# A change to a kernel

A Trainium2 kernel in Tile. Each change is traced through the code before it is run; then its result is given, and at the end why.

## The inputs

From the reference program:

~~~python
kernel_name = 'mk_conv_seq_d2_conv_nchw256_46142e'
def setup_inputs(seed: int = 0):
    np.random.seed(seed)
    _w = jnp.asarray
    def _rec_inputs():
        import jax
        import jax.numpy as jnp
        _gk = jax.random.key(seed)
        x = 7.22e-05 + 1 * jax.random.normal(jax.random.fold_in(_gk, 1), (8, 256, 64, 64), jnp.float32)
        return x
    x = _rec_inputs()
    def _L0_conv_setup():
        import jax, jax.numpy as jnp
        import numpy as np
        B, C, H, W = (8, 256, 64, 64)
        HEADS = 8
        R = 4
        EPS = 1e-06
        key = jax.random.key(seed)
        ks = jax.random.split(key, 6)
        s = lambda k, shape: jax.random.normal(k, shape, jnp.float32) * 0.02
        return {'x': jax.random.normal(ks[0], (B, C, H, W), jnp.float32), 'w_q': s(ks[1], (C, C)), 'w_kv': s(ks[2], (2 * C, C)), 'w_sr': s(ks[3], (C, C, R, R)), 'norm_g': jnp.ones((C,), jnp.float32), 'norm_b': jnp.zeros((C,), jnp.float32), 'w_out': s(ks[4], (C, C)), 'gamma_s': jnp.ones((1,), jnp.float32)}
    _L0_conv_all = _L0_conv_setup()
    _L0_conv_in = {k: v for k, v in _L0_conv_all.items() if k in ('w_q', 'w_kv', 'w_sr', 'norm_g', 'norm_b', 'w_out', 'gamma_s', )}
    del _L0_conv_all
    def _L1_conv_setup():
        import jax, jax.numpy as jnp
        import numpy as np
        DIM = 8
        ATT_EPS = 1e-15
        BN_EPS = 1e-06
        def _relu_linear_att(ms, H, W):
            B = ms.shape[0]
            d = DIM
            qkv = ms.reshape(B, -1, 3 * d, H * W).transpose(0, 1, 3, 2)
            q = jax.nn.relu(qkv[..., :d])
            k = jax.nn.relu(qkv[..., d:2 * d])
            v = qkv[..., 2 * d:]
            v = jnp.pad(v, ((0, 0), (0, 0), (0, 0), (0, 1)), constant_values=1.0)
            kv = jnp.einsum('bhnd,bhne->bhde', k, v)
            out = jnp.einsum('bhnd,bhde->bhne', q, kv)
            out = out[..., :-1] / (out[..., -1:] + ATT_EPS)
            return out.transpose(0, 1, 3, 2).reshape(B, -1, H, W)
        key = jax.random.key(seed)
        ks = jax.random.split(key, 6)
        B, C, H, W = (8, 256, 64, 64)
        td = 256
        return {'x': jax.random.normal(ks[0], (B, C, H, W), jnp.float32), 'w_qkv': jax.random.normal(ks[1], (3 * td, C), jnp.float32) * 0.05, 'w_dw': jax.random.normal(ks[2], (3 * td, 1, 5, 5), jnp.float32) * 0.05, 'w_pw': jax.random.normal(ks[3], (96, 8, 8), jnp.float32) * 0.05, 'w_proj': jax.random.normal(ks[4], (C, 2 * td), jnp.float32) * 0.05, 'bn_gamma': jnp.ones((C,), jnp.float32), 'bn_beta': jnp.zeros((C,), jnp.float32), 'bn_mean': jnp.zeros((C,), jnp.float32), 'bn_var': jnp.ones((C,), jnp.float32)}
    _L1_conv_all = _L1_conv_setup()
    _L1_conv_in = {k: v for k, v in _L1_conv_all.items() if k in ('w_qkv', 'w_dw', 'w_pw', 'w_proj', 'bn_gamma', 'bn_beta', 'bn_mean', 'bn_var', )}
    del _L1_conv_all
    return {
        "x": x,
        "L0_conv_w_q": _L0_conv_in["w_q"],
        "L0_conv_w_kv": _L0_conv_in["w_kv"],
        "L0_conv_w_sr": _L0_conv_in["w_sr"],
        "L0_conv_norm_g": _L0_conv_in["norm_g"],
        "L0_conv_norm_b": _L0_conv_in["norm_b"],
        "L0_conv_w_out": _L0_conv_in["w_out"],
        "L0_conv_gamma_s": _L0_conv_in["gamma_s"],
        "L1_conv_w_qkv": _L1_conv_in["w_qkv"],
        "L1_conv_w_dw": _L1_conv_in["w_dw"],
        "L1_conv_w_pw": _L1_conv_in["w_pw"],
        "L1_conv_w_proj": _L1_conv_in["w_proj"],
        "L1_conv_bn_gamma": _L1_conv_in["bn_gamma"],
        "L1_conv_bn_beta": _L1_conv_in["bn_beta"],
        "L1_conv_bn_mean": _L1_conv_in["bn_mean"],
        "L1_conv_bn_var": _L1_conv_in["bn_var"],
    }
~~~

## The kernel

This version passes the check below. Parts that the changes do not touch are left out, as marked.

~~~python
from contextlib import ExitStack
from types import SimpleNamespace
import concourse.bass as bass
import concourse.tile as tile
from concourse import mybir
from concourse._compat import with_exitstack
from concourse.masks import make_identity
F32 = mybir.dt.float32
AF = mybir.ActivationFunctionType
ALU = mybir.AluOpType
AX = mybir.AxisListType
P = 128
C = 256
HH = WW = 64
HW = HH * WW
R = 4
NB = HH // R
NB2 = 2 * NB
NK = NB * NB
HEADS = 8
D0 = C // HEADS
D1 = 8
NH = P // D1
KS = 5
QB = 512
NG = HW // QB
LN_EPS = 1e-6
BN_EPS = 1e-6
ATT_EPS = 1e-15
E_BUFS = 12
SUM_MAX = 1e17
INVERSE_MAX = 1e25
PW = WW + KS - 1
RS = 16
NS = HH // RS
BR = QB // WW
PE_TAPS = 6
# ... lines 38 to 54 left out
):
    nc = tc.nc
    B = x.shape[0]
    const = ctx.enter_context(tc.tile_pool(name="g_const", bufs=1))
    xpool = ctx.enter_context(tc.tile_pool(name="g_xpool", bufs=2))
    one = ctx.enter_context(tc.tile_pool(name="g_one", bufs=1))
    two = ctx.enter_context(tc.tile_pool(name="g_two", bufs=2))
    psum = ctx.enter_context(tc.tile_pool(name="g_psum", bufs=1, space=bass.MemoryType.PSUM))
    def bank(name):
        return psum.tile([P, 512], F32, tag="mm", name=name, bufs=4)
    def load_x(b):
        xt = xpool.tile([P, 2, HW], F32, tag="x", name=f"x_g")
        src = x[b].rearrange("(c p) n -> p c n", p=P)
        for i in range(4):
            n = HW // 4
            nc.sync.dma_start(xt[:, :, i * n : (i + 1) * n], src[:, :, i * n : (i + 1) * n])
        return xt
    def load(src, name):
        t = const.tile(list(src.shape), F32, tag=name, name=name)
        nc.sync.dma_start(t, src)
        return t
    wsr = const.tile([P, 2, R * R, C], F32, tag="wsr", name="wsr")
# ... lines 77 to 88 left out
    ident = const.tile([P, P], F32, tag="ident", name="ident")
    make_identity(nc, ident)
    mean_w = const.tile([P, P], F32, tag="mean_w", name="mean_w")
    nc.vector.memset(mean_w, 1.0 / C)
    mhalf = const.tile([P, 2], F32, tag="mhalf", name="mhalf")
    nc.vector.memset(mhalf, -0.5)
    wbd = const.tile([P, 6, P], F32, tag="wbd", name="wbd")
# ... lines 96 to 104 left out
    wtap = const.tile([P, 2, PE_TAPS, P], F32, tag="wtap", name="wtap")
# ... lines 106 to 108 left out
    bn = const.tile([P, 3, 2], F32, tag="bn", name="bn")
# ... lines 110 to 115 left out
    def steps(todo):
        for _ in todo:
            pass
    def keys_values(b, xt, kk, vv):
        taps_x = xt.rearrange("p c (i r j s) -> p c i r j s", r=R, s=R, j=WW // R)
        xr = two.tile([P, 2, NK], F32, tag="e", name=f"xr_g", bufs=4)
# ... lines 122 to 143 left out
        sq = two.tile([P, 2, NK], F32, tag="e", name=f"sq_g", bufs=4)
# ... lines 145 to 157 left out
        rstd = two.tile([P, 2, 2], F32, tag="rstd", name=f"rstd_g")
        nc.vector.tensor_scalar_add(rstd[:, 0], var[:, 0:2], LN_EPS)
        nc.gpsimd.tensor_tensor(rstd[:, 1], rstd[:, 0], mhalf, ALU.pow)
        wide = two.tile([P, 2, P], F32, tag="e", name=f"wide_g", bufs=4)
# ... lines 162 to 189 left out
    def layer0(b, xt):
        kk = one.tile([P, 2, NK], F32, tag="kk", name=f"kk_g")
        vv = one.tile([P, 2, C], F32, tag="vv", name=f"vv_g")
        yield from keys_values(b, xt, kk, vv)
        def queries(g, c):
# ... lines 195 to 203 left out
            qs = two.tile([P, QB], F32, tag="q", name=f"q_g_{g}_{c}")
            nc.scalar.mul(qs, ps, D0**-0.5)
            return qs
        def scores(w):
# ... lines 208 to 210 left out
            sc = psum.tile([P, 2, NK], F32, tag="sc", name=f"sc_{u}", bufs=2)
# ... lines 212 to 216 left out
            nmax = two.tile([P, 2], F32, tag="nmax", name=f"nmax_{u}")
            nc.vector.tensor_reduce(nmax, sc, AX.X, ALU.max, negate=True)
            w["e"] = two.tile([P, 2, NK], F32, tag="e", name=f"e_{u}", bufs=4)
# ... lines 220 to 227 left out
        def turned(w):
            u = "_".join(map(str, w["at"]))
            pt = bank(f"et_g_{u}").rearrange("p (k j n) -> p k j n", k=2, j=2)
            for kc in range(2):
                for j in range(2):
                    nc.tensor.transpose(pt[:, kc, j], w["e"][:, j, kc * P : (kc + 1) * P], ident)
            w["et"] = two.tile([P, 2, 2, P], F32, tag="et", name=f"et_g_{u}", bufs=3)
            nc.scalar.copy(w["et"], pt)
        def valued(w):
            g, c, h, bp = w["at"]
            if h == bp == 0:
                w["group"]["av"] = psum.tile([P, 4, 4, D0], F32, tag="av", name=f"av_g_{g}_{c}")
# ... lines 240 to 249 left out
        def normed(w):
            u = f"g_{w['at'][0]}_{w['at'][1]}"
            rsum = two.tile([P, 4, 4], F32, tag="rsum", name=f"rsum_{u}")
            nc.vector.reciprocal(rsum, w["sums"])
            tok = two.tile([P, 4, 4, D0], F32, tag="tok", name=f"tok_{u}", bufs=3)
            nc.vector.tensor_tensor(
                tok, w["group"]["av"], rsum.unsqueeze(3).to_broadcast([P, 4, 4, D0]), ALU.mult
            )
            return tok
        def rows_again(g, c, tok):
            pt = bank(f"a_g_{g}_{c}")
            for blk in range(4):
                nc.tensor.transpose(
                    pt[:, blk * P : (blk + 1) * P], tok[:, blk].rearrange("p h d -> p (h d)"), ident
                )
            a = two.tile([P, QB], F32, tag="att", name=f"att_g_{g}_{c}")
            nc.scalar.copy(a, pt)
            return a
        def added(g, att):
            cols = slice(g * QB, (g + 1) * QB)
            for oc in range(2):
                ps = bank(f"o_g_{g}_{oc}")
                for c in range(2):
                    nc.tensor.matmul(
                        ps, wout[:, c, oc * P : (oc + 1) * P], att[c], start=(c == 0), stop=(c == 1)
                    )
                nc.vector.scalar_tensor_tensor(
                    xt[:, oc, cols], ps, gam[:, 0:1], xt[:, oc, cols], ALU.mult, ALU.add
                )
# ... lines 279 to 281 left out
        for n in range(len(order) + 6):
            if n < len(order):
                g, c, h, bp = order[n]
                if n % per == 0:
                    u = f"g_{g}_{c}"
                    sums = two.tile([P, 4, 4], F32, tag="sums", name=f"sums_{u}")
# ... lines 288 to 306 left out
    def qkv_strip(b, xt, chunk, s, made):
        u = f"g_{chunk}_{s}"
        st = two.tile([P, RS + 4, PW], F32, tag="strip", name=f"strip_{u}", bufs=4)
# ... lines 310 to 334 left out
    def tap_view(st, tap, row, rows):
        dy, dx = tap // KS, tap % KS
        return st[:, row + dy : row + dy + rows, dx : dx + WW]
    def depthwise(st, dw, chunk, which):
        for i, tap in enumerate(which):
            src, w = tap_view(st, tap, 0, RS), wdw[:, chunk, tap : tap + 1]
            if i == 0:
                nc.vector.tensor_scalar_mul(dw, src, w)
            else:
                nc.vector.scalar_tensor_tensor(dw, src, w, dw, ALU.mult, ALU.add)
            yield
    def inside(name, st, func):
        flat = two.tile([P, RS * WW], F32, tag="flat", name=name)
        nc.scalar.activation(
            flat.rearrange("p (r w) -> p r w", w=WW), st[:, 2 : RS + 2, 2 : PW - 2], func
        )
        return flat
    def kv_sums(b, t, s, strips, dws, sums, kvm):
        if s == 0:
            sums[t] = psum.tile([P, 2, C], F32, tag="kv", name=f"kv_g_{t}")
# ... lines 355 to 358 left out
        for i in range(n_tiles):
# ... lines 360 to 370 left out
            kt = two.tile([P, 2, P], F32, tag="kt", name=f"kt_{u}")
            nc.scalar.activation(kt, pt[:, :, 0], AF.Relu)
            vt = two.tile([P, 2, P + 1], F32, tag="vt", name=f"vt_{u}")
# ... lines 374 to 385 left out
        if s == NS - 1:
            for src in range(2):
                m = one.tile([P, P + NH], F32, tag=f"kvm{t}{src}", name=f"kvm_g_{t}_{src}")
# ... lines 389 to 392 left out
    def apply(b, s, xt, strips, dws, kvm):
# ... lines 394 to 411 left out
        for k in range(RS // BR):
            u = f"g_{s}_{k}"
            att = one.tile([P, 4, QB], F32, tag="att1", name=f"att1_{u}")
            tok = None
            for i in range(QB // P + 1):
                last, tok = tok, None
                if i < QB // P:
                    tok = two.tile([P, 2, 2, P], F32, tag="tok", name=f"tok1_{u}_{i}", bufs=3)
                    den = two.tile([P, 2, 2, 2, NH], F32, tag="den", name=f"den_{u}_{i}")
# ... lines 421 to 446 left out
            for oc in range(2):
# ... lines 448 to 452 left out
                y = two.tile([P, QB], F32, tag="y", name=f"y_{u}_{oc}")
# ... lines 454 to 459 left out
    def layer1(b, xt):
        jobs = [(2 * part + t, s, taps) for t in range(2) for s in range(NS) for part in (1, 2)]
        jobs += [(t, s, dve_taps) for s in range(NS) for t in range(2)]
        sums, kvm = {}, {}
        use, pace, ready, pair = iter(()), 1.0, [], []
        steps(qkv_strip(b, xt, *jobs[0][:2], ready))
        for n, (chunk, s, which) in enumerate(jobs):
            st = ready.pop()
            dw = two.tile([P, RS, WW], F32, tag="dw", name=f"dw_g_{chunk}_{s}", bufs=4)
# ... lines 469 to 497 left out
def phase(dy, dx):
    return dy // 2 * 8 + dx // 2 * 4 + dy % 2 * 2 + dx % 2
@with_exitstack
def first_pass(ctx: ExitStack, tc: tile.TileContext, a, fine, planes, x2d, kd, vd, wtd):
    nc = tc.nc
    B = a.x.shape[0]
    const = ctx.enter_context(tc.tile_pool(name="const", bufs=1))
    nilpool = ctx.enter_context(tc.tile_pool(name="nilpool", bufs=1))
    xpools = [[ctx.enter_context(tc.tile_pool(name=f"xpool{i}{j}", bufs=1)) for j in range(2)] for i in range(2)]
    keys = ctx.enter_context(tc.tile_pool(name="keys", bufs=1))
    made = ctx.enter_context(tc.tile_pool(name="made", bufs=1))
    two = ctx.enter_context(tc.tile_pool(name="two", bufs=2))
    rest = ctx.enter_context(tc.tile_pool(name="rest", bufs=2))
    halves = ctx.enter_context(tc.tile_pool(name="halves", bufs=1))
    psum_early = ctx.enter_context(tc.tile_pool(name="psum_early", bufs=1, space=bass.MemoryType.PSUM))
    psum = ctx.enter_context(tc.tile_pool(name="psum", bufs=1, space=bass.MemoryType.PSUM))
    def bank(name):
        return psum.tile([P, 512], F32, tag="mm", name=name, bufs=5)
    def load(src, name):
        consts[name] = (nilpool if name == "wsmall" else const).tile(list(src.shape), F32, tag=name, name=name)
        nc.sync.dma_start(consts[name], src)
    consts, x_tiles = {}, {}
    def new_x(b):
        x_tiles[b] = [
            pool.tile([P, 2, n * QB], F32, tag="x", name=f"x{i}_{b}")
            for i, (pool, n) in enumerate(zip(xpools[b % 2], (6, 2)))
        ]
    def strips(b, s, n=1):
        t, at = (x_tiles[b][0], s) if s < 6 else (x_tiles[b][1], s - 6)
        return t[:, :, at * QB : (at + n) * QB]
    def load_x(b):
        new_x(b)
        for s in range(NG):
            load_strip(b, s)
    def load_strip(b, s):
        src = a.xp[b].rearrange("(c p) n -> p c n", p=P)
        cols = slice(s * QB, (s + 1) * QB)
        nc.sync.dma_start(strips(b, s), src[:, :, cols])
    def load_consts():
        for n, src in (
            ("wq", a.w_q), ("wkv", a.w_kv), ("vec", a.vecs), ("gam", a.gamma_s), ("wout", a.w_out),
            ("wqkv", a.w_qkv), ("wsmall", a.w_small),
        ):
            load(src, n)
        combine_weights()
    combined = halves.tile([P, 3, 4, P], F32, tag="combined", name="combined")
    def combine_weights():
        w = consts["wqkv"].rearrange("p c (j r o) -> p c j r o", j=3, r=2)
        a11, a12, a21, a22 = (w[:, c, :, r] for r in range(2) for c in range(2))
        s1, s2, s3, s4 = (combined[:, :, i] for i in range(4))
        nc.vector.tensor_add(s1, a21, a22)
        nc.vector.tensor_sub(s2, s1, a11)
        nc.vector.tensor_sub(s3, a11, a21)
        nc.vector.tensor_sub(s4, a12, s2)
    ident = const.tile([P, P], F32, tag="ident", name="ident")
    make_identity(nc, ident)
    mean_w = const.tile([P, P], F32, tag="mean_w", name="mean_w")
    nc.vector.memset(mean_w, 1.0 / C)
    ones_w = const.tile([P, D0], F32, tag="ones_w", name="ones_w")
    nc.vector.memset(ones_w, 1.0)
    mhalf = const.tile([P, 2], F32, tag="mhalf", name="mhalf")
    nc.vector.memset(mhalf, -0.5)
    seen = const.tile([P, 4 * B * NG], F32, tag="seen", name="seen")
    nil = nilpool.tile([NB2 + 2, 8 * P], F32, tag="nil", name="nil")
    nc.gpsimd.memset(nil, 0.0)
    def border(b):
        v = vd[b].rearrange("n y x e -> y x n e")
        src = nil.rearrange("p (n e) -> p n e", n=8)
        for i in (0, NB2 + 1):
            tc.keep_in_program_order(nc.sync.dma_start(v[i], src))
            tc.keep_in_program_order(nc.sync.dma_start(v[1 : NB2 + 1, i], src[:NB2]))
    def conv_weights():
        for j in (2, 3, 0, 1):
            wd = made.tile([P, 16, 6, 16], F32, tag="wd", name=f"wd_{j}", bufs=1)
            nc.sync.dma_start(wd[:, :, :4], a.w_big[:, j].rearrange("p g (n f) -> p g n f", n=4))
            tc.keep_in_program_order(nc.vector.tensor_add(wd[:, :, 4:], wd[:, :, 0:4:2], wd[:, :, 1:4:2]))
            for i in range(8):
                w = made.tile([P, 2, 6 * 16, D1], F32, tag="wb", name=f"wb_{j}_{i}", bufs=1)
# ... lines 576 to 587 left out
    def keys_values(b):
        ln = lambda name: keys.tile([P, 2, NK], F32, tag="ln", name=f"{name}_{b}", bufs=3)
        xr = ln("xr")
        ps = psum_early.tile([P, QB], F32, tag="sr", name=f"sr_{b}").rearrange("p (o k) -> p o k", o=2)
        taps = sorted((phase(dy, dx), dy * R + dx) for dy in range(R) for dx in range(R))
        for f, tap in taps:
            w = keys.tile([P, 2, C], F32, tag="wsr", name=f"wsr_{b}_{f}", bufs=4)
# ... lines 595 to 626 left out
        rstd = two.tile([P, 2, 2], F32, tag="rstd", name=f"rstd_{b}")
# ... lines 628 to 641 left out
        kk = two.tile([P, 2, NK], F32, tag="kk", name=f"kk_{b}")
        vv = two.tile([P, 2, C], F32, tag="vv", name=f"vv_{b}")
# ... lines 644 to 660 left out
    def queries(b, s, c):
# ... lines 662 to 670 left out
        qs = two.tile([P, QB], F32, tag="q", name=f"q_{b}_{s}_{c}")
        nc.scalar.copy(qs, ps)
        return qs
    def scores(b, s, c, kc, qs):
# ... lines 675 to 681 left out
        for h in range(4):
            e = two.tile([P, QB], F32, tag="e", name=f"e_{b}_{s}_{c}_{kc}_{h}", bufs=E_BUFS)
# ... lines 684 to 688 left out
    def catch_up():
        was, late[:] = list(late), []
        for f in was:
            f()
    def valued(b, s, c, kc, es):
        if kc == 0:
            sums["av"] = psum_early.tile([P, QB], F32, tag="av", name=f"av_{b}_{s}_{c}")
        for h in range(4):
            cols = slice(h * D0, (h + 1) * D0)
            nc.tensor.matmul(
                sums["av"][cols],
                vvs[b][:, kc, c * P + h * D0 : c * P + (h + 1) * D0],
                es[h],
                start=(kc == 0),
                stop=(kc == 1),
            )
    def joined(es0, es1):
        for h in range(4):
            nc.gpsimd.tensor_tensor(es1[h], es0[h], es1[h], ALU.add)
    def counted(b, s, c, es):
        sums["den"] = psum_early.tile([P, QB], F32, tag="den", name=f"den_{b}_{s}_{c}")
        for h in range(4):
            nc.tensor.matmul(sums["den"][h * D0 : (h + 1) * D0], ones_w, es[h], start=True, stop=True)
    def copied(b, s, c):
        att[b, s, c] = rest.tile([P, QB], F32, tag="att", name=f"att_{b}_{s}_{c}", bufs=4)
        nc.scalar.copy(att[b, s, c], sums["av"])
    def normed(b, s, c):
        den = sums["den"]
        i = 2 * ((b * NG + s) * 2 + c)
        turn = rest.tile([P, NB, D0], F32, tag="rden", name=f"rden_{b}_{s}_{c}", bufs=1)
        one = two.tile([P, NB], F32, tag="one", name=f"one_{b}_{s}_{c}")
        tc.keep_in_program_order(nc.vector.transpose(turn.rearrange("p n d -> p (n d)"), den))
        nc.vector.reciprocal(one, turn[:, :, 0])
        r = rest.tile([P, NB, D0], F32, tag="rall", name=f"rall_{b}_{s}_{c}", bufs=1)
# ... lines 723 to 725 left out
        def noted():
            for k, t in enumerate((turn[:, :, 0], one)):
                copy = two.tile([P, NB], F32, tag="copy", name=f"copy_{b}_{s}_{c}_{k}")
                tc.keep_in_program_order(
                    nc.scalar.activation(copy, t, AF.Copy, accum_out=seen[:, i + k : i + k + 1])
                )
        late.append(noted)
    def added(b, s, att, oc):
        xt, cols = strips(b, s), slice(s * QB, (s + 1) * QB)
        ps = bank(f"o_{b}_{s}_{oc}")
        for c in range(2):
            nc.tensor.matmul(ps, consts["wout"][:, c, oc * P : (oc + 1) * P], att[c], start=(c == 0), stop=(c == 1))
        nc.vector.scalar_tensor_tensor(
            xt[:, oc], ps, consts["gam"][:, 0:1], xt[:, oc], ALU.mult, ALU.add
        )
        nc.sync.dma_start(x2d[b][oc * P : (oc + 1) * P, cols], xt[:, oc])
    quarters = {}
    def differences(b, g):
        x = strips(b, 2 * g, 2).rearrange("p c (h n) -> p c h n", h=2)
        b11, b12, b21, b22 = (x[:, c, h] for c in range(2) for h in range(2))
        t = halves.tile([P, 4, QB], F32, tag="differences", name=f"differences_{b}_{g}", bufs=1)
        t1, t2, t3, t4 = (t[:, i] for i in range(4))
        nc.vector.tensor_sub(t1, b12, b11)
        nc.vector.tensor_sub(t2, b22, t1)
        nc.gpsimd.tensor_tensor(t3, b22, b12, ALU.subtract)
        nc.vector.tensor_sub(t4, t2, b21)
        quarters[b, g] = b11, b21, b22, t1, t2, t3, t4
    def new_stage(b, g, j):
        st = rest.tile([P, 4, NB + 1, NB + 1], F32, tag=f"stage{j % 2}", name=f"stage_{b}_{g}_{j}", bufs=1)
        nc.gpsimd.memset(st[:, :, 0 if g // 2 else NB], 0.0)
        nc.gpsimd.memset(st[:, :, :, 0 if g % 2 else NB], 0.0)
        return st
    def qkv(b, g, pair):
# ... lines 759 to 765 left out
        if pair:
            turned = [
                rest.tile([P, NB // 2, 4, D0], F32, tag=f"turned{j}", name=f"turned_{b}_{g}_{j}", bufs=1) for j in js
            ]
        def product(i, w, x):
            ps = bank(f"qkv_{name}_{i}")
            nc.tensor.matmul(ps, w, x, start=True, stop=True)
            return ps
        def part(i):
            return halves.tile([P, QB], F32, tag=f"part{i}", name=f"part_{name}_{i}", bufs=1)
        def ended(r, h, u, ps, op=ALU.add):
# ... lines 777 to 783 left out
            whole = halves.tile([P, QB], F32, tag="whole", name=f"whole_{name}_{r}_{h}", bufs=6)
            nc.vector.tensor_tensor(whole, u, ps, op)
            def turn():
                tc.keep_in_program_order(
                    nc.vector.transpose(
                        turned[r][:, :, 2 * h : 2 * h + 2].rearrange("p y f e -> p f y e"),
                        whole.rearrange("p (f y e) -> p f y e", f=2, y=NB // 2),
                    )
                )
                if stages:
                    tc.keep_in_program_order(nc.scalar.copy(inside, rows(whole)))
# ... lines 795 to 814 left out
        def ready(r):
            if turned:
                late.append(lambda: stored(r))
            else:
                stored(r)
        u = {}
        def p1():
            ps = product(1, w[:, 0, 0], b11)
            u[1] = part(1)
            nc.scalar.copy(u[1], ps)
        def p2():
            ended(0, 0, u[1], product(2, w[:, 1, 0], b21))
        def p6():
            u[2] = part(2)
            nc.vector.tensor_add(u[2], u[1], product(6, s2, t2))
        def p7():
            u[3] = part(3)
            nc.vector.tensor_add(u[3], u[2], product(7, s3, t3))
        def p4():
            ended(1, 0, u[3], product(4, w[:, 1, 1], t4), ALU.subtract)
        def p5():
            ps = product(5, s1, t1)
            ended(1, 1, u[3], ps)
            u[4] = part(4)
            nc.vector.tensor_add(u[4], u[2], ps)
            ready(1)
        def p3():
            ended(0, 1, u[4], product(3, s4, b22))
            ready(0)
# ... lines 844 to 862 left out
    def qkv_lazy(b, g, pair):
        made = []
        def go(i):
            def run():
                if i == 0:
                    made.extend(qkv(b, g, pair))
                made[i]()
            return run
        return [go(i) for i in range(7)]
# ... lines 872 to 927 left out
    both = halves.tile([P, 2], F32, tag="both", name="both")
# ... lines 929 to 931 left out
    fits = halves.tile([P, 4], F32, tag="fits", name="fits")
# ... lines 933 to 937 left out
def second_pass(ctx: ExitStack, tc: tile.TileContext, a, planes, kd, vd, wtd, kvd, attd):
    nc = tc.nc
    B = a.x.shape[0]
    def pool(name, bufs=1):
        return ctx.enter_context(tc.tile_pool(name=name, bufs=bufs))
    late, const = pool("late2", 2), pool("const2")
    first, second, small, mid, odd, w_taps, pairs, sides, between, third, third_w, w_q, two, more = (
        pool("first2"), pool("second2"), pool("small2", 2), pool("mid2"), pool("odd2"), pool("taps2"),
        pool("pairs2", 2), pool("sides2", 2), pool("between2", 2), pool("third2"), pool("third_w2"), pool("wq2"),
        pool("two2", 2), pool("more2"),
    )
    psums = {
        tag: ctx.enter_context(tc.tile_pool(name=f"psum_{tag}", bufs=1, space=bass.MemoryType.PSUM))
        for tag in ("cv", "raw", "sums", "few", "ng")
    }
    def bank(tag, name, bufs=1, n=512):
        return psums[tag].tile([P, n], F32, tag=tag, name=name, bufs=bufs)
# ... lines 955 to 957 left out
    def load_weights(u, what, g):
        t, k, b = units[u]
        if g == 0:
            home = (second if k % 2 else first) if what else (third_w if k % 2 else w_q)
            wt[t, k, what] = home.tile([P, 4, 6 * P], F32, tag=f"w{what}_{k % 2}", name=f"w{what}_{t}_{k}")
        nc.sync.dma_start(wt[t, k, what][:, g], wtd[2 * what + t][:, 4 * k + g])
    def load_cells(u, what):
        t, k, b = units[u]
        home = (odd if u % 2 else first) if what else (more if u % 2 else third)
        d = home.tile([P, 4, (NB + 1) ** 2], F32, tag=f"d{what}_{u % 2}", name=f"d{what}_{u}")
        nc.sync.dma_start(d, planes[b, 2 * what + t][4 * k : 4 * k + 4].rearrange("g p e -> p g e"))
        grids[u, what] = d.rearrange("p g (y x) -> p g y x", x=NB + 1)
    def load_tokens(u):
        t, k, b = units[u]
        kq = (odd if u % 2 else first).tile([P, 2, 4, P], F32, tag=f"kq_{u % 2}", name=f"kq_{u}")
# ... lines 973 to 977 left out
        vq = (first, odd, second)[u % 3].tile([P, 4, 6 * P], F32, tag=f"vq_{u % 3}", name=f"vq_{u}")
# ... lines 979 to 984 left out
    def paired(u, what):
        d = grids[u, what]
        c = (pairs if what else late).tile([P, 2 + what, 4, (NB + 1) * NB // 2], F32, tag=f"c{what}", name=f"c{what}_{u}")
        v = c.rearrange("p n g (y x) -> p n g y x", x=NB // 2)
        d0, d1, d2 = (d[:, :, :, i : i + NB - 1 : 2] for i in range(3))
        nc.vector.tensor_sub(v[:, 0], d0, d1)
        nc.vector.tensor_sub(v[:, 1], d2, d1)
        if what:
            nc.gpsimd.tensor_copy(v[:, 2], d1)
        cells[u, what] = c
# ... lines 995 to 1000 left out
    def load(home, src, name):
        t = home.tile(list(src.shape), F32, tag=name, name=name)
        nc.sync.dma_start(t, src)
        return t
    taps = []
    def load_taps(t):
        taps.append((more if t else w_taps).tile([P, 4, 36, D1], F32, tag="taps", name=f"taps_{t}"))
        nc.sync.dma_start(taps[t], a.w_taps[:, 4 * t : 4 * t + 4])
# ... lines 1009 to 1014 left out
    ones = const.tile([P, 1], F32, tag="ones", name="ones")
    nc.vector.memset(ones, 1.0)
    eps = late.tile([P, 1], F32, tag="eps", name="eps", bufs=1)
    nc.vector.memset(eps, ATT_EPS)
    kts, reds, raws, mraws, state, few, qs, bds, done = {}, {}, {}, {}, {}, {}, {}, {}, {}
    def reduced(u, what, t):
        r = mid.tile([P, 4, P], F32, tag=f"red_{what}", name=f"red_{what}_{u}", bufs=1)
        nc.gpsimd.tensor_tensor(r, t[0], t[1], ALU.add)
        nc.gpsimd.tensor_tensor(r[:, :2], r[:, :2], r[:, 2:], ALU.add)
        nc.gpsimd.tensor_tensor(r[:, 0], r[:, 0], r[:, 1], ALU.add)
        reds[u, what] = r[:, 0]
    def positive(u):
        kq = kqs[u]
        tc.keep_in_program_order(nc.scalar.activation(kq, kq, AF.Relu))
        reduced(u, "raw", (kq[:, 0], kq[:, 1]))
    def convolve(u, what, i):
# ... lines 1031 to 1033 left out
        for g in range(4):
            for da in range(2):
# ... lines 1036 to 1040 left out
                if what:
                    nc.tensor.matmul(out, x, m, start=(da == 0), stop=(da == 1))
                else:
                    if i == 2:
                        out = out.rearrange("p (y x) -> p y x", y=NB)
                    nc.tensor.matmul(out, m, x, start=(da == 0), stop=(da == 1))
        if i == 2:
            both = (between if what else late).tile([P, QB], F32, tag="both", name=f"both{what}_{u}")
            nc.scalar.copy(both, ps)
            home = (second if u % 2 else sides) if what else two
            r = home.tile([P, 2, 4, P], F32, tag=f"r{what}", name=f"r{what}_{u}", bufs=2 - what)
            state[u, what] = (r, both)
            (kts if what else qs)[u] = r
        else:
            r, both = state[u, what]
            s = sides.tile([P, QB], F32, tag="s", name=f"s{what}_{u}_{i}")
            nc.vector.tensor_add(s, ps, both)
            nc.scalar.activation(r[:, i].rearrange("p h n -> p (h n)"), s, AF.Relu)
    def summed_raw(u):
        kq, vq = kqs.pop(u), vqs[u]
        ps = bank("raw", f"raw_{u}")
        for i in range(8):
# ... lines 1063 to 1072 left out
    def summed(u):
        kt, vq = kts.pop(u), vqs.pop(u)
        kt = kt.rearrange("p q h (n e) -> p q h n e", n=4)
        ps = bank("sums", f"sums_{u}")
# ... lines 1077 to 1086 left out
        t, k, b = units[u]
        reduced(u, "agg", (kt[:, 0].rearrange("p h n e -> p n h e"), kt[:, 1].rearrange("p h n e -> p n h e")))
        p = small.tile([P, 36, D1], F32, tag="p", name=f"p_{u}", bufs=1)
        nc.vector.tensor_mul(p, ps[:, : 36 * D1].rearrange("p (n e) -> p n e", e=D1), taps[t][:, k])
        s = small.tile([P, 2, D1], F32, tag="kv", name=f"kv_{u}")
        nc.vector.tensor_reduce(s[:, 0], p.rearrange("p n e -> p e n"), AX.X, ALU.add)
        x = small.tile([P, D1, D1], F32, tag="mixed", name=f"mixed_{u}")
        nc.vector.tensor_mul(x, mix[:, 4 * t + k], s[:, 0].unsqueeze(1).to_broadcast([P, D1, D1]))
        nc.vector.tensor_reduce(s[:, 1], x, AX.X, ALU.add)
        m = small.tile([P, D0 + 4], F32, tag="m", name=f"m_{u}")
# ... lines 1097 to 1103 left out
    def ended_raw(u):
        t, k, b = units[u]
        ps = raws.pop(u)
        col = ps[:, 64:65]
        nc.tensor.matmul(col, reds.pop((u, "raw")), ones, start=True, stop=True)
        m = small.tile([P, D0 + 1], F32, tag="mraw", name=f"mraw_{u}")
        nc.vector.tensor_copy(m[:, :D0], ps[:, :D0])
        nc.vector.tensor_copy(m[:, D0:], col)
        mraws[u] = m
    def stored_raw(u):
        t, k, b = units[u]
        tc.keep_in_program_order(nc.sync.dma_start(kvd[b, t][:, k], mraws.pop(u)))
    def ended(u):
        few[u] = bank("few", f"few_{u}")
        col, m = few[u][:, :1], state[u, "m"]
        nc.tensor.matmul(col, reds.pop((u, "agg")), ones, start=True, stop=True)
        nc.vector.tensor_scalar_mul(m[:, D0:], msk, col)
    def spread(u):
        ps = few.pop(u)[:, 64 : 64 + D0 + 4]
        nc.tensor.matmul(ps, rep_w, state.pop((u, "m")), start=True, stop=True)
        r = small.tile([P, D0 + 4], F32, tag="rep", name=f"rep_{u}")
        nc.scalar.copy(r, ps)
        bd = two.tile([P, 4, P + 16], F32, tag="bd", name=f"bd_{u}", bufs=3)
        nc.gpsimd.tensor_tensor(
            bd[:, :, :P].rearrange("p h (f e) -> p h f e", e=D1),
            r[:, :D0].rearrange("p (h e) -> p h e", e=D1).unsqueeze(2).to_broadcast([P, 4, 16, D1]),
            pix.unsqueeze(1).unsqueeze(3).to_broadcast([P, 4, 16, D1]),
            ALU.mult,
        )
        nc.gpsimd.tensor_tensor(
            bd[:, :, P:],
            r[:, D0:].unsqueeze(2).to_broadcast([P, 4, 16]),
# ... lines 1136 to 1139 left out
    def applied(u, par):
# ... lines 1141 to 1145 left out
        den = late.tile([P, 2, 4, 16], F32, tag="den", name=f"den_{u}_{par}")
        nc.scalar.activation(den[:, 0], pn[:, :, P : P + 16], AF.Identity, bias=eps)
        nc.vector.reciprocal(den[:, 1], den[:, 0])
        tok = late.tile([P, 16, D0], F32, tag="tok", name=f"tok_{u}_{par}")
        nc.vector.tensor_tensor(
            tok.rearrange("p f (h e) -> p h f e", e=D1),
            pn[:, :, :P].rearrange("p h (f e) -> p h f e", e=D1),
            den[:, 1].unsqueeze(3).to_broadcast([P, 4, 16, D1]),
            ALU.mult,
        )
        if par == 0:
            done[u] = two.tile([P, 16, D0, 2], F32, tag="att", name=f"att_{u}")
        nc.vector.transpose(done[u][:, :, :, par], tok)
    def stored(u):
        t, k, b = units[u]
        c0 = P * t + D0 * k
        src = done.pop(u).rearrange("p f e q -> p (f e q)")
        put = nc.sync.dma_start(attd[b][c0 : c0 + D0].rearrange("c j n -> j c n"), src)
        if u < n_all - 3:
            tc.keep_in_program_order(put)
    positive(0)
    paired(0, 1)
    for u in range(n_all + 3):
        p, q, r = u - 1, u - 2, u - 3
        now, was, conv, out = u < n_all, 0 <= p < n_all, 0 <= q < n_all, 0 <= r < n_all
        if 0 < u < n_all:
            summed_raw(u)
        if 1 < u < n_all - 1:
            load_tokens(u + 1)
        if 0 < p < n_all:
            load_cells(p, 0)
        if was:
            stored_raw(p)
        if r > 0:
            stored(r - 1)
        if was:
            summed(p)
        if now:
            convolve(u, 1, 2)
        if out:
            applied(r, 0)
        if u + 1 < n_all:
            paired(u + 1, 1)
        if now:
            convolve(u, 1, 0)
            if u == 0:
# ... lines 1192 to 1196 left out
        if u == 0:
# ... lines 1198 to 1200 left out
            load_taps(1)
        if was:
            ended(p)
        if conv:
# ... lines 1205 to 1210 left out
        if u + 1 < n_all:
            positive(u + 1)
        if was:
            spread(p)
        if conv:
            convolve(q, 0, 1)
        if now and u + B < n_all:
            b = units[u][2]
            load_weights(u + B - b, 1 if b < 4 else 0, b % 4)
    stored(n_all - 1)
@with_exitstack
def third_pass(ctx: ExitStack, tc: tile.TileContext, a, planes, x2d, kvd, attd, out):
    nc = tc.nc
    B = a.x.shape[0]
    late = ctx.enter_context(tc.tile_pool(name="late3", bufs=2))
    data, flattened = (ctx.enter_context(tc.tile_pool(name=name, bufs=2)) for name in ("data3", "flattened3"))
    const = ctx.enter_context(tc.tile_pool(name="const3", bufs=1))
    results = ctx.enter_context(tc.tile_pool(name="results3", bufs=2))
    psums = {
        tag: ctx.enter_context(tc.tile_pool(name=f"psum_{tag}", bufs=2, space=bass.MemoryType.PSUM))
        for tag in ("p", "n", "at")
    }
    halves = ctx.enter_context(tc.tile_pool(name="halves3", bufs=2))
    steps = [(b, half, cls) for b in range(B) for half in range(2) for cls in range(4)]
    n_all = len(steps)
    kvms, aggs, raws, xss, flats, atts, ys, sides = {}, {}, {}, {}, {}, {}, {}, {}
    msk = data.tile([P, P], F32, tag="msk", name="msk", bufs=1)
    nc.sync.dma_start(msk, a.mask)
    def load_sums(b):
        kvp = data.tile([P, 2, 4, D0 + 1], F32, tag="kvp", name=f"kvp_{b}")
# ... lines 1241 to 1243 left out
        kva = data.tile([P, 2, D0 + 1], F32, tag="kva", name=f"kva_{b}")
        nc.vector.tensor_add(kva, kvp[:, :, 0], kvp[:, :, 1])
        m = data.tile([P, 2, P + NH], F32, tag="kvm", name=f"kvm_{b}")
# ... lines 1247 to 1255 left out
    def loads(n):
# ... lines 1257 to 1259 left out
        raw = data.tile([P, 2, 4, 8 * (NB + 1)], F32, tag="raw", name=f"raw_{n}", bufs=3)
# ... lines 1261 to 1269 left out
        xs = data.tile([P, 2, 4, P], F32, tag="xs", name=f"xs_{n}", bufs=5)
        for c in range(2):
            nc.sync.dma_start(
                xs[:, c],
                x2d[b][c * P : (c + 1) * P].rearrange("p (k f h n) -> p k f h n", k=4, f=4, h=2)[
                    :, cls, :, half
                ],
            )
        xss[n] = xs
        if cls == 0:
            g = data.tile([P, 2, 2, 1024], F32, tag="agg", name=f"agg_{n}")
# ... lines 1281 to 1286 left out
    def flat(n, t):
        b, half, cls = steps[n]
        if t == 0:
            flats[n] = flattened.tile([P, 2, 4, P], F32, tag="q", name=f"q_{n}")
        col = cls % 2
        src = raws[n].rearrange("p t f (y x) -> p t f y x", x=NB + 1)
        for f in range(0, 4, 2):
            step = nc.scalar.activation(
                flats[n][:, t, f : f + 2].rearrange("p f (y x) -> p f y x", y=8),
                src[:, t, f : f + 2, :, col : col + NB],
                AF.Relu,
            )
            if n > 0:
                tc.keep_in_program_order(step)
            yield
    loads(0)
    vec = const.tile([P, 6, 2], F32, tag="vec", name="vec")
    nc.sync.dma_start(vec, a.vecs)
    wproj = const.tile([P, 4, C], F32, tag="wproj", name="wproj")
    nc.sync.dma_start(wproj, a.w_proj)
    loads(1)
    ident = const.tile([P, P], F32, tag="ident", name="ident")
    make_identity(nc, ident)
    mhalf = const.tile([P, 2], F32, tag="mhalf", name="mhalf")
    nc.vector.memset(mhalf, -0.5)
    eps = const.tile([P, 1], F32, tag="eps", name="eps")
    nc.vector.memset(eps, ATT_EPS)
    bn = const.tile([P, 3, 2], F32, tag="bn", name="bn")
    inv, shift = bn[:, 0], bn[:, 1]
    nc.vector.tensor_scalar_add(bn[:, 2], vec[:, 5], BN_EPS)
    nc.gpsimd.tensor_tensor(inv, bn[:, 2], mhalf, ALU.pow)
    nc.vector.tensor_mul(inv, inv, vec[:, 2])
    nc.vector.tensor_mul(shift, vec[:, 4], inv)
    nc.vector.tensor_sub(shift, vec[:, 3], shift)
    ones = const.tile([P, P], F32, tag="ones", name="ones")
    nc.vector.memset(ones, 1.0)
    scales = psums["at"].tile([P, 512], F32, tag="at", name="scales")
    diag = const.tile([P, 2, P], F32, tag="diag", name="diag")
# ... lines 1325 to 1327 left out
    wide = const.tile([P, C], F32, tag="wide", name="wide")
# ... lines 1329 to 1331 left out
    combined = const.tile([P, 5, 2, P], F32, tag="combined", name="combined")
# ... lines 1333 to 1338 left out
    def applied(n, i):
        b, half, cls = steps[n]
        q, kvm = flats[n], kvms[b]
        pn = psums["n"].tile([P, 1024], F32, tag="n", name=f"n_{n}_{i}").rearrange("p (j n) -> p j n", j=4)
        for j in range(4):
            f, t = 2 * i + j // 2, j % 2
            step = nc.tensor.matmul(pn[:, j, : P + NH], q[:, t, f], kvm[:, t], start=True, stop=True)
            tc.keep_in_program_order(step)
        den = data.tile([P, 2, 4, NH], F32, tag="den", name=f"den_{n}_{i}")
        tc.keep_in_program_order(nc.scalar.activation(den[:, 0], pn[:, :, P : P + NH], AF.Identity, bias=eps))
        nc.vector.reciprocal(den[:, 1], den[:, 0])
        tok = late.tile([P, 4, P], F32, tag="tok", name=f"tok_{n}_{i}", bufs=3)
        nc.vector.tensor_tensor(
            tok.rearrange("p j (h e) -> p j h e", e=D1),
            pn[:, :, :P].rearrange("p j (h e) -> p j h e", e=D1),
            den[:, 1].unsqueeze(3).to_broadcast([P, 4, NH, D1]),
            ALU.mult,
        )
        return tok
    def turned(n, i, tok):
        if i == 0:
            atts[n] = late.tile([P, 2, 2, 2 * P], F32, tag="att", name=f"att_{n}", bufs=3)
        pa = psums["at"].tile([P, 512], F32, tag="at", name=f"at_{n}_{i}")
        for j in range(4):
            out = pa.rearrange("p (t j f n) -> p t j f n", t=2, j=2, f=2)[:, j % 2, :, j // 2]
            nc.tensor.transpose(out, tok[:, j], ident)
        nc.scalar.copy(atts[n][:, i].rearrange("p t n -> p (t n)"), pa)
    def agg(n, i):
        b, half, cls = steps[n]
        f = 4 * cls + 2 * i
        return aggs[b, half][:, :, :, f : f + 2].rearrange("p t j f n -> p t j (f n)")
    def early_side(n):
        sides[n] = halves.tile([P, 4, 2, 2, P], F32, tag="sides", name=f"sides_{n}")
        nc.vector.tensor_sub(sides[n][:, 0], agg(n, 1), agg(n, 0))
    def late_sides(n):
        t1, t2, t3, t4 = (sides[n][:, i] for i in range(4))
        raw0, raw1 = (atts[n][:, i].rearrange("p t (j n) -> p t j n", j=2) for i in range(2))
        nc.gpsimd.tensor_tensor(t2, raw1, t1, ALU.subtract)
        nc.gpsimd.tensor_tensor(t3, raw1, agg(n, 1), ALU.subtract)
        nc.gpsimd.tensor_tensor(t4, t2, raw0, ALU.subtract)
    banks, outs, parts = {}, {}, {}
    def product(n, place, w, x, first=False):
        for t in range(2):
            step = nc.tensor.matmul(
                place.rearrange("p (j n) -> p j n", j=2),
                w[:, t],
                x[:, t],
                start=first and t == 0,
                stop=t == 1,
                skip_group_check=True,
            )
            tc.keep_in_program_order(step)
    def quarter(n, oc, i):
        return outs[n][:, oc, i].rearrange("p f (j n) -> p j f n", j=2)
    def split(t):
        return t.rearrange("p (j f n) -> p j f n", j=2, f=2)
    def first_products(n):
        xy, zb = (psums["p"].tile([P, 512], F32, tag=f"p{i}", name=f"p{i}_{n}", bufs=1) for i in range(2))
        banks[n] = x, y, z = xy[:, :C], xy[:, C:], zb[:, :C]
        outs[n] = halves.tile([P, 2, 2, 2, P], F32, tag="z", name=f"z_{n}")
        parts[n] = halves.tile([P, 3, C], F32, tag="parts", name=f"parts_{n}")
        product(n, x, a11, agg(n, 0), first=True)
        nc.scalar.activation(parts[n][:, 0], x, AF.Identity, bias=shift[:, 0:1])
        product(n, y, a12, atts[n][:, 0].rearrange("p t (j n) -> p t j n", j=2))
        nc.vector.tensor_add(quarter(n, 0, 0), split(parts[n][:, 0]), split(y))
    def second_products(n):
        x, y, z = banks[n]
        product(n, x, s2, sides[n][:, 1])
        nc.scalar.activation(parts[n][:, 1], x, AF.Identity, bias=shift[:, 0:1])
        product(n, z, s1, sides[n][:, 0], first=True)
        nc.scalar.activation(parts[n][:, 2], z, AF.Identity, bias=shift[:, 1:2])
        product(n, x, s3, sides[n][:, 2])
        nc.vector.tensor_add(quarter(n, 1, 1), split(parts[n][:, 2]), split(x))
    def last_products(n):
        x, y, z = banks.pop(n)
        product(n, x, minus, sides[n][:, 3])
        tc.keep_in_program_order(
            nc.scalar.activation(quarter(n, 1, 0), split(x), AF.Identity, bias=shift[:, 1:2])
        )
        product(n, z, s4, atts.pop(n)[:, 1].rearrange("p t (j n) -> p t j n", j=2))
        nc.vector.tensor_add(quarter(n, 0, 1), split(parts.pop(n)[:, 1]), split(z))
        sides.pop(n)
    def finished(n, oc, i):
        b, half, cls = steps[n]
        if cls == oc == i == 0:
            ys[b, half] = results.tile([P, 2, HW // 2], F32, tag="y", name=f"y_{b}_{half}")
        y = ys[b, half]
        yv = y.rearrange("p c (y a i x b j) -> p c a b i j y x", y=8, a=2, i=2, x=NB, b=2, j=2)
        (nc.vector if i else nc.gpsimd).tensor_tensor(
            yv[:, oc, cls // 2, cls % 2, i],
            outs[n][:, oc, i].rearrange("p f (y x) -> p f y x", x=NB),
            xss[n][:, oc, 2 * i : 2 * i + 2].rearrange("p f (y x) -> p f y x", x=NB),
            ALU.add,
        )
        if cls == 3 and i == 1:
            cols = slice(half * (HW // 2), (half + 1) * (HW // 2))
            ready.append((out[b].rearrange("(c p) n -> p c n", p=P)[:, oc, cols], y[:, oc]))
    def some(pieces):
        return next(pieces, None)
# ... lines 1438 to 1441 left out
    for n in range(n_all + 3):
        m = n - 2
        now, was, then = n < n_all, 0 <= n - 1 < n_all, 0 <= m < n_all
        if n + 2 < n_all:
            loads(n + 2)
            for dst, src in ready:
                tc.keep_in_program_order(nc.sync.dma_start(dst, src))
            ready = []
        pieces = (x for t in range(2) for x in flat(n + 1, t)) if n + 1 < n_all else iter(())
        if then:
            first_products(m)
            finished(m, 0, 0)
        if m > 0:
            finished(m - 1, 0, 1)
        if now:
            early_side(n)
        if was:
            for i in range(2):
                turned(n - 1, i, toks.pop((n - 1, i)))
            late_sides(n - 1)
        if then:
# ... lines 1463 to 1465 left out
        some(pieces)
        if now:
            toks[n, 0] = applied(n, 0)
            some(pieces)
# ... lines 1470 to 1477 left out
def kernel_body(ctx: ExitStack, tc: tile.TileContext, a, out):
    nc = tc.nc
    B = a.x.shape[0]
    flag = ctx.enter_context(tc.tile_pool(name="flag", bufs=1))
    fine = flag.tile([P, 1], mybir.dt.int32, tag="fine", name="fine")
    dram = ctx.enter_context(tc.tile_pool(name="dram", bufs=1, space=bass.MemoryType.DRAM))
    def scratch(name, shape):
        return dram.tile(shape, F32, tag=name, name=name)
# ... lines 1486 to 1501 left out
def _conv(np, w_dw):
    w = np.zeros((4, D1, 4, 6, NH, 4, R * R), np.float32)
    w_dw = w_dw.reshape(6, NH, D1, KS, KS)
    def place(big, small, d):
        return 4 * d + (small if big else 2 + small)
    for k in range(4):
        for f in range(4):
# ... lines 1509 to 1516 left out
def _taps(np, w_dw):
    w = np.zeros((4, 4, D1, 8, 3, 3, 4, D1), np.float32)
    w_dw = w_dw.reshape(8, 4, D1, KS, KS)
    for f in range(4):
        for y in range(6):
            for x in range(6):
                ty, tx = y - f // 2, x - f % 2
                if 0 <= ty < KS and 0 <= tx < KS:
                    w[:, f, :, :, y // 2, x // 2, y % 2 * 2 + x % 2] = w_dw[:, :, :, ty, tx].transpose(1, 0, 2)[:, None]
    return w.reshape(P, 8, 36, D1)
def _layout(np, a):
    def rows(m):
        m = m.reshape((m.shape[0] // P, P) + m.shape[1:])
        return np.ascontiguousarray(np.swapaxes(m, 0, 1))
    def by_part(m):
        m = m.reshape((C // D1, 3, D1) + m.shape[1:])
        return np.swapaxes(m, 0, 1).reshape((3 * C,) + m.shape[3:])
# ... lines 1534 to 1546 left out
    return {
# ... lines 1548 to 1565 left out
        "replicate": np.tile(np.eye(D1, dtype=np.float32), (NH, R * R)),
        "pixel": np.kron(np.eye(R * R, dtype=np.float32), np.ones((D1, 1), np.float32)),
    }
def build(arrays, out_shape):
    import concourse.bacc as _bacc
    nc = _bacc.Bacc("TRN2", target_bir_lowering=False, num_devices=1, dynamic_dma_scratch_size=1024)
    args = {
        n: nc.dram_tensor(f"in_{n}_dram", a.shape, mybir.dt.from_np(a.dtype), kind="ExternalInput").ap()
        for n, a in arrays.items()
    }
    out = nc.dram_tensor("out_0_dram", out_shape, F32, kind="ExternalOutput").ap()
    with tile.TileContext(nc) as tc:
        kernel_body(tc, SimpleNamespace(**args), out)
    return nc
def kernel(**inputs):
    import numpy as np
    from concourse.bass_utils import run_bass_kernel_spmd
    arrays = _layout(np, {n: np.asarray(v) for n, v in inputs.items()})
    nc = build(arrays, arrays["x"].shape)
    r = run_bass_kernel_spmd(nc, [{f"in_{n}_dram": a for n, a in arrays.items()}], core_ids=[0])
    return r.results[0]["out_0_dram"].reshape(inputs["x"].shape)
~~~

## The check

Each version is built for the chip and then run in the instruction-level simulator with its race detector on. The run must end, and the outputs must be finite and agree with the reference within bounds. A version can fail by a data race, a semaphore race, a deadlock, NaN or inf, wrong values, a read of memory that it has not written, or a refusal by the build. The simulator fills memory that was never written with NaN and refuses most reads of bytes that still belong to an earlier tile. Tile gives a tile its slot at its first write; tiles of one tag take their slots in the order in which the code first writes them, while other ready work may be reordered; a deadlock over slots is found when the kernel is built.

## Change 1, to the kernel above

~~~diff
--- before.py
+++ after.py
@@ -1346,14 +1346,15 @@
             tc.keep_in_program_order(step)
         den = data.tile([P, 2, 4, NH], F32, tag="den", name=f"den_{n}_{i}")
         tc.keep_in_program_order(nc.scalar.activation(den[:, 0], pn[:, :, P : P + NH], AF.Identity, bias=eps))
-        nc.vector.reciprocal(den[:, 1], den[:, 0])
+        tc.keep_in_program_order(nc.vector.reciprocal(den[:, 1], den[:, 0]))
         tok = late.tile([P, 4, P], F32, tag="tok", name=f"tok_{n}_{i}", bufs=3)
-        nc.vector.tensor_tensor(
+        scaled = nc.vector.tensor_tensor(
             tok.rearrange("p j (h e) -> p j h e", e=D1),
             pn[:, :, :P].rearrange("p j (h e) -> p j h e", e=D1),
             den[:, 1].unsqueeze(3).to_broadcast([P, 4, NH, D1]),
             ALU.mult,
         )
+        tc.keep_in_program_order(scaled)
         return tok
     def turned(n, i, tok):
         if i == 0:
@@ -1369,7 +1370,7 @@
         return aggs[b, half][:, :, :, f : f + 2].rearrange("p t j f n -> p t j (f n)")
     def early_side(n):
         sides[n] = halves.tile([P, 4, 2, 2, P], F32, tag="sides", name=f"sides_{n}")
-        nc.vector.tensor_sub(sides[n][:, 0], agg(n, 1), agg(n, 0))
+        tc.keep_in_program_order(nc.vector.tensor_sub(sides[n][:, 0], agg(n, 1), agg(n, 0)))
     def late_sides(n):
         t1, t2, t3, t4 = (sides[n][:, i] for i in range(4))
         raw0, raw1 = (atts[n][:, i].rearrange("p t (j n) -> p t j n", j=2) for i in range(2))
@@ -1400,7 +1401,7 @@
         product(n, x, a11, agg(n, 0), first=True)
         nc.scalar.activation(parts[n][:, 0], x, AF.Identity, bias=shift[:, 0:1])
         product(n, y, a12, atts[n][:, 0].rearrange("p t (j n) -> p t j n", j=2))
-        nc.vector.tensor_add(quarter(n, 0, 0), split(parts[n][:, 0]), split(y))
+        tc.keep_in_program_order(nc.vector.tensor_add(quarter(n, 0, 0), split(parts[n][:, 0]), split(y)))
     def second_products(n):
         x, y, z = banks[n]
         product(n, x, s2, sides[n][:, 1])
@@ -1408,7 +1409,7 @@
         product(n, z, s1, sides[n][:, 0], first=True)
         nc.scalar.activation(parts[n][:, 2], z, AF.Identity, bias=shift[:, 1:2])
         product(n, x, s3, sides[n][:, 2])
-        nc.vector.tensor_add(quarter(n, 1, 1), split(parts[n][:, 2]), split(x))
+        tc.keep_in_program_order(nc.vector.tensor_add(quarter(n, 1, 1), split(parts[n][:, 2]), split(x)))
     def last_products(n):
         x, y, z = banks.pop(n)
         product(n, x, minus, sides[n][:, 3])
@@ -1416,7 +1417,7 @@
             nc.scalar.activation(quarter(n, 1, 0), split(x), AF.Identity, bias=shift[:, 1:2])
         )
         product(n, z, s4, atts.pop(n)[:, 1].rearrange("p t (j n) -> p t j n", j=2))
-        nc.vector.tensor_add(quarter(n, 0, 1), split(parts.pop(n)[:, 1]), split(z))
+        tc.keep_in_program_order(nc.vector.tensor_add(quarter(n, 0, 1), split(parts.pop(n)[:, 1]), split(z)))
         sides.pop(n)
     def finished(n, oc, i):
         b, half, cls = steps[n]
@@ -1424,12 +1425,14 @@
             ys[b, half] = results.tile([P, 2, HW // 2], F32, tag="y", name=f"y_{b}_{half}")
         y = ys[b, half]
         yv = y.rearrange("p c (y a i x b j) -> p c a b i j y x", y=8, a=2, i=2, x=NB, b=2, j=2)
-        (nc.vector if i else nc.gpsimd).tensor_tensor(
+        step = (nc.vector if i else nc.gpsimd).tensor_tensor(
             yv[:, oc, cls // 2, cls % 2, i],
             outs[n][:, oc, i].rearrange("p f (y x) -> p f y x", x=NB),
             xss[n][:, oc, 2 * i : 2 * i + 2].rearrange("p f (y x) -> p f y x", x=NB),
             ALU.add,
         )
+        if i == 1:
+            tc.keep_in_program_order(step)
         if cls == 3 and i == 1:
             cols = slice(half * (HW // 2), (half + 1) * (HW // 2))
             ready.append((out[b].rearrange("(c p) n -> p c n", p=P)[:, oc, cols], y[:, oc]))
~~~

### Trace

1. The hunks, in order. All are in `third_pass`.
 - `applied`: the vector `reciprocal` into `den[:, 1]` (data3, tag "den", 2 slots) is wrapped in `tc.keep_in_program_order`.
 - `applied`: the vector multiply into `tok` (late3, tag "tok", bufs=3), reading `pn` (PSUM tag "n", 2 slots), is named `scaled` and wrapped.
 - `early_side`: the vector subtraction writing `sides[n][:, 0]` (halves3, tag "sides") is wrapped.
 - `first_products`: the vector add into `quarter(n, 0, 0)` (tag "z"), reading `parts` and bank p0 columns `y`, is wrapped.
 - `second_products`: the vector add into `quarter(n, 1, 1)`, reading `x` of p0, is wrapped.
 - `last_products`: the vector add into `quarter(n, 0, 1)`, reading `z` of p1, is wrapped.
 - `finished`: the add is named `step` and wrapped when `i == 1`, which is the vector case.
 No shape, index, tag or operand changes.

2. Legality and values. The wrapped calls are the same instructions with the same operands. `scaled` and `step` are local names assigned immediately before use. `step` in `finished` is a new local of that function and shadows nothing read there. The arithmetic is unchanged, and so is the space. What changes is only the order: the wrapped vector instructions of one trip must now keep the order in which the code writes them. Question: is that written order feasible with the slots available?

3. Loop facts. With B = 8, `steps` has 8*2*4 = 64 entries, so `n_all` = 64 and n runs from 0 to 66. Within a trip the printed order is: `loads(n + 2)` and output stores; `first_products(m)`, `finished(m, 0, 0)`; `finished(m - 1, 0, 1)`; `early_side(n)`; `turned(n - 1, i)`, `late_sides(n - 1)`; the left-out block under `if then:`; `some(pieces)`; `applied(n, 0)`; then a left-out tail. Here m = n - 2.

4. `tok`, first wrapped pair. `applied(n, 0)` and presumably `applied(n, 1)` write two tiles in trip n, and `turned(n - 1, i, toks.pop(...))` reads them one trip later, before `applied(n, 0)` is written. Three slots therefore suffice in written order: at `applied(n, 0)` both tiles of n - 1 have had their last reader written already. `den` is read only by its own `reciprocal` and multiply, so two slots suffice. `pn` is likewise read only inside `applied`. The matmuls filling `pn` are already pinned on the tensor engine, and the activation is pinned on the scalar engine. No obstacle here.

5. `z`, tag "z", 2 slots. `outs[m]` is first written by the add in `first_products(m)` in trip m + 2. `finished(m - 1, 0, 1)` in the same trip still reads `outs[m - 1]`, so two tiles are live there. `outs[m - 2]` was last read, by the printed lines, in trip m + 1 through `finished(m - 2, 0, 1)`. The remaining `finished` calls are in left-out lines, so their places cannot be fixed here. The printed ones close for two slots.

6. `sides`, tag "sides". The pool is `halves = ...tile_pool(name="halves3", bufs=2)`, and `halves.tile([P, 4, 2, 2, P], F32, tag="sides", name=f"sides_{n}")` gives no bufs of its own, so there are 2 slots. The first write of each tile is the subtraction in `early_side(n)`.
 - Trip 0: `early_side(0)` takes slot 0.
 - Trip 1: `early_side(1)` takes slot 1. `late_sides(0)` fills t2, t3 and t4 of tile 0.
 - Trip 2: m = 0. `first_products(0)` runs, then `early_side(2)` wants a slot, which must be that of `sides[0]`.
 Question: have all readers of `sides[0]` been written before `early_side(2)`?

7. Readers of `sides[0]` after `late_sides(0)`: `second_products(0)` reads `sides[n][:, 1]`, `sides[n][:, 0]` and `sides[n][:, 2]`, and `last_products(0)` reads `sides[n][:, 3]`. Their call lines are among those left out. Their place is still bounded: both use `banks[n]`, which `first_products(0)` sets in trip 2 (`banks[n] = x, y, z = ...`). Between `first_products(m)` and `early_side(n)` the printed lines are only `finished(m, 0, 0)` and `finished(m - 1, 0, 1)`, with nothing left out. So both functions are written after `early_side(2)`, wherever exactly they are called. Three `sides` tiles overlap in written order against 2 slots.

8. How the version before the change gets through. There `early_side(2)` is not pinned, so the scheduler may hold it until the matmuls of step 0 have read `sides[0]`. The other vector work of that trip does not read `sides[2]`: `late_sides(1)` uses `sides[1]`, and the products use `sides[0]`. The subtraction simply slips later than where it is written.

9. With the pin, follow the chain in trip 2.
 - `early_side(2)` waits for the release of `sides[0]`, which needs every accessor, including the matmul `product(n, x, minus, sides[n][:, 3])` of `last_products(0)`.
 - That matmul writes `x`, columns 0 to 255 of bank p0. It must follow the read of `x` in `nc.vector.tensor_add(quarter(n, 1, 1), split(parts[n][:, 2]), split(x))` of `second_products(0)`, a write after a read of the same PSUM columns.
 - That `tensor_add` is now pinned too, on the same vector engine, and is written after `early_side(2)`. It must therefore be issued after it.
 - So `early_side(2)` waits on the matmul, the matmul on the add, and the add on `early_side(2)`. The cycle is closed.

10. Can the cycle be escaped? `sides[1]` cannot give up its slot instead: `late_sides(1)`, written after `early_side(2)`, still writes t2 to t4 into it, and its products come only in trip 3. "p0" has `bufs=1`, and in any case `minus` must accumulate into the very `x` that the add reads, so no other bank can take it. If the pin orders kept instructions across engines as well, the kept matmuls of `product` also stand behind `early_side(2)`, and the cycle is only shorter. A middle trip, n = 30, repeats it with `sides[30]` against `sides[28]`. Trips 64 to 66 have `now` false and make no new tile, but trip 2 comes first.

11. Remaining places. The add in `last_products` reads `z` after the s4 matmul and is written after both; alone it forms no cycle. `finished` with i = 1 reads `outs` and `xss`, whose "xs" tiles have 5 slots, and writes into `y`; the printed call `finished(m - 1, 0, 1)` closes. The pins add no unordered access, so nothing points to a race or to wrong values.

12. Weighing. The one fault found is certain on every schedule: a vector instruction that needs the third of two "sides" slots is pinned ahead of the vector add on which the release of the oldest slot depends. A slot deadlock is found while the kernel is built, before any value is computed. The forecast is a deadlock, reported at the build, at the first write of `sides_2`.

Verdict before the run: it deadlocks (chance of passing: 3 in 100).

### Result

The version deadlocked.

~~~text
DeadlockException: Deadlock detected!
Tile sides_2_29582 (needed by I-29583, InstTensorTensor from kernel.py::1373) is waiting for a slot of tag 'sides' of pool 'halves3' (bufs=2); all of that tag's slots are held by sides_0_29485, sides_1_29518.
Tile xs_5_29645 (needed by I-29646, InstDMACopy from kernel.py::1272) is waiting for a slot of tag 'xs' of pool 'data3' (bufs=5); all of that tag's slots are held by xs_0_29426, xs_1_29439, xs_2_29482, xs_3_29515, xs_4_29564.
Tile raw_6_29720 (needed by I-29721, InstDMACopy from kernel.py::1263) is waiting for a slot of tag 'raw' of pool 'data3' (bufs=3); all of that tag's slots are held by raw_3_29512, raw_4_29561, raw_5_29642.
Tile agg_8_29893 (needed by I-29894, InstDMACopy from kernel.py::1282) is waiting for a slot of tag 'agg' of pool 'data3' (bufs=2); all of that tag's slots are held by agg_0_29429, agg_4_29567.
Tile kvm_2_30529 (needed by I-30530, InstTensorTensor from kernel.py::1248) is waiting for a slot of tag 'kvm' of pool 'data3' (bufs=2); all of that tag's slots are held by kvm_0_29418, kvm_1_29882.
Tile kva_4_31821 (needed by I-31822, InstTensorTensor from kernel.py::1245) is waiting for a slot of tag 'kva' of pool 'data3' (bufs=2); all of that tag's slots are held by kva_2_30527, kva_3_31174.
Tile kvp_6_33111 (needed by I-33112, InstDMACopy from kernel.py::1242) is waiting for a slot of tag 'kvp' of pool 'data3' (bufs=2); all of that tag's slots are held by kvp_4_31817, kvp_5_32464.
If the tiles on a line above must be live at the same time, raise bufs= for their tag or give some of them another tag.
  line 1587, in kernel: nc = build(arrays, arrays["x"].shape)
  line 1580, in build: with tile.TileContext(nc) as tc:
~~~

## Trying a fix

Steps 6 to 10 found this fault: the message has `sides_2` waiting at line 1373 while `sides_0` and `sides_1` hold both slots. A repair must write the kept subtraction after `last_products(m)`. Calling it one trip later, just before `turned` and `late_sides`, does so without a third slot.

~~~diff
--- before.py
+++ after.py
@@ -1457,7 +1457,6 @@
         if m > 0:
             finished(m - 1, 0, 1)
-        if now:
-            early_side(n)
         if was:
+            early_side(n - 1)
             for i in range(2):
                 turned(n - 1, i, toks.pop((n - 1, i)))
~~~

`p0` has one slot and kept matmuls, so `last_products(m)` must precede the next trip's `first_products`. Every reader of `sides_0` is then written before `sides_2` begins in trip 3. Trips 1 to 64 make all 64 tiles, each before `late_sides` and `first_products` of its step. No space is added and `agg` stays live. The risk is a second cycle through the other pins, in left-out `finished` calls, which the printed lines make unlikely. Chance of passing: 88 in 100.

The patched version passed the check.

The patched version passes with two "sides" slots and all pins of change 1 kept, so the patch cures the fault for the check; it was not run on a chip. "A repair must write the kept subtraction after `last_products(m)`" is too strong: with pins that bind one engine, a place after the add into `quarter(n, 1, 1)` also breaks the cycle. Given up is the subtraction's head start of one trip over `late_sides`.

## Why change 1 failed

The rule that decides the case is that the pinned vector instructions of one trip keep their written order, while a slot is freed only after its tile's last access. It comes from the pins in the code, the stated slot rule and the message. Before change 1 the subtraction in `early_side` and the add in `second_products` were free to move, so the subtraction could slip behind the reads of the oldest tile.

On a chip. The build stops while the instructions are being ordered, so no program exists and nothing reaches a chip.

The trace in hindsight. The forecast was right. Step 7 decided it, by placing both product functions after `early_side(2)`, and step 9 closed the cycle. One step is false in a detail: step 8 says "The other vector work of that trip does not read `sides[2]`: `late_sides(1)` uses `sides[1]`", but all three subtractions in `late_sides` are `nc.gpsimd.tensor_tensor`, so that is not vector work. The conclusion is unaffected. Step 11 passes over a count: it names the 5 "xs" slots and says that `finished(m - 1, 0, 1)` "closes", but in written order that call still reads `xss[n - 3]` after `loads(n + 2)`, which makes six tiles. The printed `xs` loads are not pinned and can slip, and the patched version passed with five slots. Step 4 guessed at `applied(n, 1)` ("presumably"), and step 7 rested on left-out call lines but bounded them through `banks[n]`.

To carry over. When instructions that first write a rotating tile are pinned to program order, count the new tile together with the tiles of that tag still awaiting an access at that written point. If the count exceeds the slots, check whether the release depends, directly or through other instructions, on a pinned instruction written later on the same engine.
